# A change to a kernel

A Trainium2 kernel in raw Bass. Each change is traced through the code before it is run; then its result is given, and at the end why.

## The inputs

The reference program's inputs, by name, type and shape:

~~~text
L0_attn_x: float32 [8, 256, 128]
L0_attn_W_q: float32 [128, 128]
L0_attn_W_k: float32 [128, 128]
L0_attn_W_v: float32 [128, 128]
L0_attn_W_o: float32 [128, 128]
L0_ffn_gate_w: float32 [8, 128]
L0_ffn_shared_gate: float32 [256, 128]
L0_ffn_shared_up: float32 [256, 128]
L0_ffn_shared_down: float32 [128, 256]
L0_ffn_r_gate: float32 [8, 256, 128]
L0_ffn_r_up: float32 [8, 256, 128]
L0_ffn_r_down: float32 [8, 128, 256]
~~~

## The kernel

This version passes the check below. Parts that the changes do not touch are left out, as marked.

~~~python
from contextlib import ExitStack
import concourse.bass as bass
from concourse import mybir
from concourse.alu_op_type import AluOpType as ALU
import numpy as np
ACT = mybir.ActivationFunctionType
AX = mybir.AxisListType
F32 = mybir.dt.float32
BF16 = mybir.dt.bfloat16
I32 = mybir.dt.int32
U32 = mybir.dt.uint32
P = 128
D = 128
B, L = 8, 256
H, DH = 16, 8
F = 256
E = 8
N = B * L
TILES = N // P
CHUNK = 4
CHUNKS = TILES // CHUNK
SLOT_TILES = TILES + E - 1
FIRST = (4, 12)
STEP = [(slice(0, f), slice(f, TILES)) for f in FIRST]
BEFORE_RSTD = 3
HELD = 4
SURE = FIRST[1] - (E - 1)
LOADS = [(0, 2), (2, SURE), (SURE, 8), (8, 12), (12, 16), (16, 20), (20, SLOT_TILES)]
HOME = [f + E - 1 for f in FIRST]
PIECES = [(0, 2), (2, 4), (4, 8), (8, 12), (12, 14), (14, TILES)]
LOAD_OF = [k for k, (j0, j1) in enumerate(LOADS) for j in range(j0, j1)]
ROW = D + 1
EPS = 1e-5
KROWS = 64
MCOL = 6 * DH
QUADS = H // 4
def build(nc, x_in, wqkv_in, wo_in, wgate_in, shgu_in, shdn_in, rgu_in, rdn_in, tab_in, tabb_in, out):
    ctx = ExitStack()
    with ctx:
        def sb(name, shape, dt):
            return ctx.enter_context(nc.sbuf_tensor(name, shape, dt))
        def sem(name):
            return ctx.enter_context(nc.semaphore(name))
        def sems(name, n):
            return [sem(f"{name}{i}") for i in range(n)]
# ... lines 46 to 111 left out
        xs_dram = nc.dram_tensor("xs_sorted", (SLOT_TILES * P, ROW), F32, kind="Internal").ap()
        xs_slots = xs_dram.rearrange("(j p) d -> p j d", p=P)
        y_dram = nc.dram_tensor("y_by_token", (N + SLOT_TILES * P, D), F32, kind="Internal").ap()
# ... lines 115 to 134 left out
        bank = [ctx.enter_context(nc.psum_tensor(f"bank{i}", [P, 512], F32)) for i in range(8)]
# ... lines 136 to 140 left out
        def logits_of(n, b):
            s = STEP[n][b]
            return logits_bank[n][b][:, 0:(s.stop - s.start) * E]
        def turned_bank(n, c):
            return bank[2 * n + c % 2]
# ... lines 146 to 149 left out
        ln_stats, ln_rstd, xn_ready = sem("ln_stats"), sem("ln_rstd"), sem("xn_ready")
        xT_filled, xT_copied = sem("xT_filled"), sem("xT_copied")
        lg_filled = sem("lg_filled")
        top_ready, tanh_ready, score_ready, onehot_ready = (sem(n) for n in ("top_ready", "tanh_ready", "score_ready", "onehot_ready"))
# ... lines 154 to 174 left out
            def __init__(self, eng, s):
                self.eng, self.s, self.n = eng, s, 0
            def note(self, ins):
                ins.then_inc(self.s, 1)
                self.n += 1
            def link(self, ins):
                ins.then_inc(self.s, 1)
                self.n += 1
                self.eng.wait_ge(self.s, self.n)
        HH = H // 2
        AHEAD = 5
        def part_at(u, t, q, rows):
            return parts[u][:, t, :, q, :, rows]
        def by_half(a_):
            return a_.rearrange("p (f h d) -> p f h d", f=2, d=DH)
        class Turn:
            def __init__(self, i):
                self.i, self.u, self.v = i, i % 2, 1 - i % 2
                has = lambda k: 0 <= i + k < B
                self.e, self.m, self.pr, self.nx, self.nx2, self.f = (has(k) for k in (0, 1, 2, 3, 4, -1))
            def unit(self, n):
                k = n + H - HH + AHEAD
                b, half, k = (self.i + k // H, k % H // HH, k % HH)
                return (b, half, k) if 0 <= b < B else None
            def early(self, late):
                c = self.i - late - (B - CHUNKS)
                return c if 0 <= c < CHUNKS - 1 else None
        def work_of(name):
            return work[uses.index(name) % 2]
        def st_bank(i, h):
            return (H * i + h) % 3
        def attention(turn):
            for i in range(-2, B + 1):
                turn(Turn(i))
        def routed(turn):
            for j in range(-1, SLOT_TILES + 1):
                turn(j, j % 2, lambda d, j=j: 0 <= j + d < SLOT_TILES)
# ... lines 212 to 214 left out
            def turn_rows(b, half, t):
                u, s = b % 2, slice(t * P, (t + 1) * P)
                sp.wait_ge(part3, 2 * b + t + 1)
                if b >= 2:
                    sp.wait_ge(st_filled, H * (b - 2) + HH * (half + 1))
                sp.dma_start_transpose(
                    qkT[u][:, half, :, :, s].rearrange("p q r s -> p (q r) s"),
                    parts[u][:, t, half].rearrange("p q h c -> p (q h c)")).then_inc(qk_turned[half][u], 16)
            def attention_rows(batches):
                for b in batches:
                    for half in range(2):
                        for t in range(2):
                            turn_rows(b, half, t)
# ... lines 228 to 276 left out
            def ffn_rstd(n, c):
                pool.wait_ge(ln_stats, n * CHUNKS + c + 1)
                s = slice(c * CHUNK, (c + 1) * CHUNK)
                st.link(g.tensor_scalar_add(rstd[:, s], meanvar[:, s, 1], EPS))
                g.tensor_tensor(rstd[:, s], rstd[:, s], neghalf[:, s], ALU.pow).then_inc(ln_rstd, 1)
            def scatter(n, b, tiles):
                pool.wait_ge(slot_ready, 2 * n + b + 1)
                pool.wait_ge(slots_cleared, 16 * (n + 1))
                first = STEP[n][b].start
                done = sum(STEP[m][b].stop - STEP[m][b].start for m in range(n))
                for i in tiles:
                    pool.wait_ge(xs_ready[b], done + i - first + 1)
                    g.indirect_dma_start(
                        xs_dram, bass.IndirectOffsetOnAxis(ap=slot[:, i:i + 1], axis=0), xs[:, i, :], None,
                        bounds_check=SLOT_TILES * P - 1, oob_is_err=False).then_inc(scattered[b], 16)
            def scatter_results(n):
                for j in range(SLOT_TILES):
                    pool.wait_ge(xg_loaded[LOAD_OF[j]], 16 * (n + 1))
                    pool.wait_ge(ys_ready, n * SLOT_TILES + j + 1)
                    g.indirect_dma_start(
                        y_dram, bass.IndirectOffsetOnAxis(ap=xg[:, j, D:ROW].bitcast(U32), axis=0), ys[:, j, :], None,
                        bounds_check=N + SLOT_TILES * P - 1, oob_is_err=False).then_inc(y_scattered[int(j >= HOME[n])], 16)
                    if n == 0:
                        beside_routed(j)
# ... lines 301 to 316 left out
                def split_max(b, half):
                    w, h0 = b % 2, half * HH
                    pool.wait_ge(s_reduced, H * b + HH * half + HH)
                    m = negmax[:, w, :, h0:h0 + HH]
                    mc = [parts[w][:, :, half, 0, :, MCOL + k] for k in range(3)]
                    st.link(g.tensor_copy(mc[0], m))
                    st.link(g.tensor_tensor(mrem[:], m, mc[0], ALU.subtract))
                    st.link(g.tensor_copy(mc[1], mrem[:]))
                    g.tensor_tensor(mc[2], mrem[:], mc[1], ALU.subtract).then_inc(m_split, 1)
                def clear_max_parts():
                    pool.wait_ge(filled["mb"], i + 1)
                    for t in range(2):
                        g.memset(part_at(u, t, 0, slice(MCOL, MCOL + 3)), 0.0)
                def rotate(t):
                    pool.wait_ge(roped, 2 * (i + 2) + t + 1)
                    g.tensor_tensor(rot[:, t, :], rc[:, t, :], rs[:, t, :], ALU.add).then_inc(rotated, 1)
                def remainder(t):
                    pool.wait_ge(part1, 2 * (i + 2) + t + 1)
                    for q in range(2):
                        cols = slice(q * D, (q + 1) * D)
                        ins = g.tensor_tensor(by_half(rem[:, t, cols]), by_half(rot[:, t, cols]), part_at(u, t, q, slice(2 * DH, 3 * DH)), ALU.subtract)
                    ins.then_inc(rem_ready, 1)
                def third(t):
                    pool.wait_ge(part2, 2 * (i + 2) + t + 1)
                    for q, at in ((0, 3), (1, 0)):
                        ins = g.tensor_tensor(
                            part_at(u, t, q, slice(at * DH, (at + 1) * DH)), by_half(rem[:, t, q * D:(q + 1) * D]),
                            part_at(u, t, q, slice(5 * DH, 6 * DH)), ALU.subtract)
                    ins.then_inc(part3, 1)
                def values(t):
                    vs = vstage[:, v, t, :].rearrange("p (f s g d) -> p f s g d", f=2, s=2, g=4)
                    vd = vx[v][:, t].rearrange("p (f s g) c -> p f s g c", f=2, s=2)
                    for k in range(2):
                        ins = g.tensor_copy(vd[:, :, k, :, k * DH:(k + 1) * DH], vs[:, :, k])
                    if t == 1:
                        ins.then_inc(vx_ready, 1)
                def inverse_std():
                    pool.wait_ge(a_stats, i + 4)
                    st.link(g.tensor_scalar_add(rstd2[:, v, :], meanvar2[:, v, :, 1], EPS))
                    g.tensor_tensor(rstd2[:, v, :], rstd2[:, v, :], neghalf[:, 0:2], ALU.pow).then_inc(a_rstd, 1)
                def normalise_rows(t):
                    pool.wait_ge(a_rstd, i + 4)
                    g.tensor_scalar(xn2[:, v, t, :], x[:, 2 * (i + 3) + t, :], meanvar2[:, v, t, 0:1], rstd2[:, v, t:t + 1],
                                    ALU.subtract, ALU.mult).then_inc(a_xn, 1)
                def spread_values():
                    pool.wait_ge(emptied["qkv1"], i + 2)
                    if i >= 1:
                        pool.wait_ge(pv_done, 8 * i)
                    values(0)
                    values(1)
# ... lines 367 to 410 left out
            def beside_routed(j):
                if j == 13:
                    turn(Turn(-3), "deviation")
                if j == 15:
                    turn(Turn(-2), "deviation")
# ... lines 416 to 423 left out
        def _(act):
            a = nc.scalar
            def copy_chunk(n, c):
                act.wait_ge(xT_filled, n * CHUNKS + c + 1)
                a.copy(xnT[:, c * 512:(c + 1) * 512], turned_bank(n, c)[:]).then_inc(xT_copied, 1)
            def tanh(n, b):
                act.wait_ge(top_ready, 2 * n + b + 1)
                a.activation(tanh_half[:, STEP[n][b]], top[:, STEP[n][b]], ACT.Tanh, scale=0.5).then_inc(tanh_ready, 1)
            def scale(n, b, tiles):
                act.wait_ge(score_ready, 2 * n + b + 1)
                for i in tiles:
                    a.activation(xs[:, i, 0:D], xn[:, i, :], ACT.Copy, scale=score[:, i:i + 1]).then_inc(xs_ready[b], 1)
            def silu(n, c):
                act.wait_ge(sg_filled, n * CHUNKS + c + 1)
                if n * CHUNKS + c:
                    act.wait_ge(sh_ready, n * CHUNKS + c)
                for k in range(2):
                    ins = a.activation(sgate[:, k, :], gate_bank[k][:], ACT.Silu)
                    ins.then_inc(ssilu, 1)
# ... lines 443 to 449 left out
                    scale(n, 0, range(FIRST[0]))
                    tanh(n, 1)
                    silu(n, 0)
                    scale(n, 1, range(FIRST[0], 10))
                    silu(n, 1)
                    scale(n, 1, range(10, TILES))
                    silu(n, 2)
                else:
                    scale(n, 0, range(HELD, FIRST[1]))
                    silu(n, 1)
                    copy_chunk(n, CHUNKS - 1)
                    tanh(n, 1)
                    silu(n, 2)
                    scale(n, 1, range(FIRST[1], TILES))
                silu(n, 3)
                r = n * SLOT_TILES
                def copy_gT(j):
                    act.wait_ge(gT_filled, r + j + 1)
                    a.copy(xgT[:, j % 2, :], gT_bank[j % 2][:, 0:P]).then_inc(gT_copied, 1)
                def turn(j, u, has):
                    if has(1):
                        act.wait_ge(gu_filled, r + j + 2)
                        if r + j + 1 >= 2:
                            act.wait_ge(rh_ready, r + j)
                        a.activation(rsg[:, 1 - u, :], gu_bank[1 - u][:, 0:F], ACT.Silu).then_inc(rsilu, 1)
                    if has(3):
                        copy_gT(j + 3)
                    if has(0):
                        act.wait_ge(hT_filled, r + j + 1)
                        if r + j >= 2:
                            act.wait_ge(ry_filled, r + j - 1)
                        a.copy(rhT[:, u, :, :].rearrange("p k s -> p (k s)"), hT_bank[:, 0:2 * P]).then_inc(hT_copied, 1)
                    if n == 0 and j >= 21 and j < 23:
                        attention_turn(Turn(-2), j - 21)
                copy_gT(0)
                copy_gT(1)
                routed(turn)
            def attention_turn(T, piece=None):
                i, u, v = T.i, T.u, T.v
                def exponentials(h):
                    act.wait_ge(st_filled, 16 * i + h + 1)
                    if i >= 1 or h >= 8:
                        act.wait_ge(pv_done, 8 * i + h // 2 - 3)
                    a.activation(probs[:, h % 8, :], stbank[st_bank(i, h)][:], ACT.Exp, scale=float(DH) ** -0.5).then_inc(exp_done, 1)
                def copy_queries(name):
                    w, seq, half = (u, i, 1) if name == "mb" else (v, i + 1, 0)
                    act.wait_ge(filled[name], seq + 1)
                    a.copy(qkT[w][:, half, 0].rearrange("p r s -> p (r s)"), work_of(name)[:].bitcast(BF16)).then_inc(emptied[name], 1)
                def part(t, rows, src, into, ready, done):
                    act.wait_ge(ready, 2 * (i + 2) + t + 1)
                    if ready is rotated and i >= 0:
                        act.wait_ge(filled["mb"], i + 1)
                    for q in range(2):
                        part_of = by_half(src[:, t, q * D:(q + 1) * D])
                        dst = part_at(u, t, q, slice(0, MCOL)).rearrange("p f h (s d) -> p f h s d", s=6)[:, :, :, into[q], :]
                        ins = a.copy(dst, part_of.unsqueeze(3).to_broadcast([P, 2, HH, rows, DH]))
                    ins.then_inc(done, 1)
                def copy_turned():
                    act.wait_ge(filled["xT"], i + 4)
                    a.copy(xnT2[:, v, :], work_of("xT")[:, 0:L]).then_inc(emptied["xT"], 1)
                first = lambda t: part(t, 3, rot, (slice(0, 6, 2), slice(1, 4)), rotated, part1)
                second = lambda t: part(t, 2, rem, (slice(1, 6, 4), slice(4, 6)), rem_ready, part2)
                if piece is not None:
                    first(piece)
                    return
                if i == -2:
                    second(0)
                    second(1)
                    copy_turned()
                    return
                for n in range(H):
                    if T.e:
                        exponentials(n)
                    if i == -1 and n == 10:
                        a.activation(table_use[:, 1:2], neghalf[:, 0:1], ACT.Exp)
                    if n == 2 and T.f:
                        act.wait_ge(pv_done, 8 * i)
                        a.copy(pvs[:].rearrange("p f s -> p (f s)"), pvbank[:]).then_inc(pv_copied, 1)
                    if i == B and n == 4:
                        silu(1, 0)
                    if n == 4 and T.pr:
                        first(0)
                    if n == 6 and T.pr:
                        first(1)
                    if n == 7 and T.pr:
                        second(0)
                    if n == (8 if i == -1 else 9) and T.pr:
                        second(1)
                    if n == 8 and T.f:
                        act.wait_ge(filled["oT"], i)
                        a.copy(oT[:], work_of("oT")[:, 0:L]).then_inc(emptied["oT"], 1)
                    if n == 12 and T.m:
                        copy_queries("ma")
                    if n == 13 and T.nx and i >= 0:
                        copy_turned()
                    if i == B - 1 and n == 13:
                        tanh(1, 0)
                    if i == B and n == 0:
                        a.activation(table_use[:, 2:3], neghalf[:, 0:1], ACT.Silu)
                        scale(1, 0, range(HELD))
            act.wait_ge(consts_set, 2)
            a.activation(table_use[:, 0:1], neghalf[:, 0:1], ACT.Silu)
            for u in range(2):
                a.copy(parts[u][:].bitcast(F32).rearrange("p t f q h c -> p (t f q h c)"), zero[:].to_broadcast([P, 2048])).then_inc(buffers_cleared, 1)
            ffn(0)
            attention(attention_turn)
            ffn(1)
        @block.vector
        def _(dve):
            v_ = nc.vector
            st = Steps(dve, dve_step)
            def normalise(o_, x_, mv, r_):
                return v_.tensor_scalar(o_, x_, mv, r_, ALU.subtract, ALU.mult)
            def moments(n, c):
                if n == 0:
                    dve.wait_ge(x_loaded[c], 16)
                else:
                    dve.wait_ge(emptied["wo"], 2 * c + 2)
                for i in range(c * CHUNK, (c + 1) * CHUNK):
                    ins = v_.bn_stats(stats[:, i, :], x[:, i, :])
                st.link(ins)
                for i in range(c * CHUNK, (c + 1) * CHUNK):
                    ins = v_.bn_aggr(meanvar[:, i, :], stats[:, i, :])
                ins.then_inc(ln_stats, 1)
            def normalise_chunk(n, c):
                dve.wait_ge(ln_rstd, n * CHUNKS + c + 1)
                for i in range(c * CHUNK, (c + 1) * CHUNK):
                    ins = normalise(xn[:, i, :], x[:, i, :], meanvar[:, i, 0:1], rstd[:, i:i + 1])
                    ins.then_inc(xn_ready, 1)
            def copy_chunk(n, c):
                dve.wait_ge(xT_filled, n * CHUNKS + c + 1)
                v_.tensor_copy(xnT[:, c * 512:(c + 1) * 512], turned_bank(n, c)[:]).then_inc(xT_copied, 1)
            def choose(n, b):
                s = STEP[n][b]
                w = s.stop - s.start
                dve.wait_ge(lg_filled, 2 * n + b + 1)
                lg = logits_of(n, b).rearrange("p (i e) -> p i e", e=E)
                lg_all = lambda a_: a_[:, s].unsqueeze(2).to_broadcast([P, w, E])
                v_.tensor_reduce(top[:, s], lg, AX.X, ALU.max).then_inc(top_ready, 1)
                dve.wait_ge(top_ready, 2 * n + b + 1)
                st.link(v_.tensor_tensor(is_top[:, s, :], lg, lg_all(top), ALU.is_equal))
                em8 = eminus8.unsqueeze(1).to_broadcast([P, w, E])
                st.link(v_.tensor_tensor(is_top[:, s, :], is_top[:, s, :], em8, ALU.mult))
                st.link(v_.tensor_reduce(first_top[:, s], is_top[:, s, :], AX.X, ALU.min))
                st.link(v_.tensor_tensor(onehot[:, s, :], em8, lg_all(first_top), ALU.is_equal))
                v_.tensor_copy(onehotb[:, s, :], onehot[:, s, :]).then_inc(onehot_ready, 1)
            def weigh(n, b):
                s = STEP[n][b]
                dve.wait_ge(tanh_ready, 2 * n + b + 1)
                v_.tensor_scalar(score[:, s], tanh_half[:, s], 0.5, 0.5, ALU.mult, ALU.add).then_inc(score_ready, 1)
            def place(n, b):
                s = STEP[n][b]
                w = s.stop - s.start
                by_tile = lambda a_: a_.unsqueeze(1).to_broadcast([P, w, E])
                by_e = lambda a_, k: a_.unsqueeze(1).to_broadcast([P, E, k])
                flat = lambda a_: a_.rearrange("p s e -> p (s e)")
                dve.wait_ge(rank_filled, 2 * n + b + 1)
                ranks = rank.rearrange("p (i e) -> p i e", e=E)
                if b == 0:
                    count = ranks[:, FIRST[n], :].unsqueeze(1).unsqueeze(3).to_broadcast([P, 2, E, 16])
                    st.link(v_.tensor_tensor(over[:], count, limits.unsqueeze(2).to_broadcast([P, 2, E, 16]), ALU.is_ge))
                    st.link(v_.tensor_reduce(pages[:, 1:3, :], over[:], AX.X, ALU.add))
                    st.note(v_.tensor_tensor(moved[:, 0, :, E:2 * E], pages_to_start[:, :, E:2 * E], by_e(pages[:, 1, :], E), ALU.mult))
                    st.link(v_.tensor_tensor(moved[:, 1], pages_to_start, by_e(flat(pages[:, 1:3, :]), 2 * E), ALU.mult))
                    st.link(v_.tensor_reduce(starts[:, 1:3, :], moved[:], AX.X, ALU.add))
                    st.note(v_.scalar_tensor_tensor(out=limit[:, 1:3, :], in0=pages[:, 1:3, :], scalar=float(P), in1=starts[:, 1:3, :], op0=ALU.mult, op1=ALU.add))
                else:
                    count = ranks[:, TILES, :].unsqueeze(2).to_broadcast([P, E, 16])
                    st.link(v_.tensor_tensor(over[:, 0], count, limits[:, 1, :].unsqueeze(1).to_broadcast([P, E, 16]), ALU.is_ge))
                    st.link(v_.tensor_reduce(pages[:, 3, :], over[:, 0], AX.X, ALU.add))
                    st.link(v_.tensor_tensor(moved[:, 1], pages_to_start, by_e(flat(pages[:, 2:4, :]), 2 * E), ALU.mult))
                    st.link(v_.tensor_reduce(starts[:, 3, :], moved[:, 1], AX.X, ALU.add))
                    st.note(v_.scalar_tensor_tensor(out=limit[:, 3, :], in0=pages[:, 3, :], scalar=float(P), in1=starts[:, 3, :], op0=ALU.mult, op1=ALU.add))
                lo = 1 + b
                st.note(v_.tensor_tensor(further[:], starts[:, lo + 1, :], starts[:, lo, :], ALU.subtract))
                st.link(v_.tensor_tensor(slot8[:, s, :], ranks[:, s, :], by_tile(starts[:, lo, :]), ALU.add))
                st.link(v_.tensor_tensor(past[:, s, :], slot8[:, s, :], by_tile(limit[:, lo, :]), ALU.is_ge))
                st.link(v_.tensor_tensor(past[:, s, :], past[:, s, :], by_tile(further[:]), ALU.mult))
                st.link(v_.tensor_tensor(slot8[:, s, :], slot8[:, s, :], past[:, s, :], ALU.add))
                st.link(v_.tensor_tensor(slot8[:, s, :], slot8[:, s, :], onehot[:, s, :], ALU.mult))
                st.link(v_.tensor_reduce(slotf[:, s], slot8[:, s, :], AX.X, ALU.add))
                v_.tensor_copy(slot[:, s], slotf[:, s]).then_inc(slot_ready, 1)
            def find_experts(n):
                st.link(v_.tensor_tensor(ended[:], flat_limit.unsqueeze(1).to_broadcast([1, SLOT_TILES, 3 * E]),
                                         tile_row[0:1, :].unsqueeze(2).to_broadcast([1, SLOT_TILES, 3 * E]), ALU.is_le))
                st.link(v_.tensor_reduce(expertf[:], ended[:], AX.X, ALU.add))
                st.link(v_.tensor_copy(expert[:], expertf[:]))
                v_.tensor_scalar(expert[:], expert[:], E - 1, None, ALU.bitwise_and).then_inc(expert_ready, 1)
            flat_limit = limit[0:1, 1:4, :].rearrange("p s e -> p (s e)")
            def shared_hidden(n, c):
                k0 = n * CHUNKS + c
                dve.wait_ge(ssilu, 2 * k0 + 2)
                if k0 >= 2:
                    dve.wait_ge(sy_filled, k0 - 1)
                for k in range(2):
                    dve.wait_ge(su_filled, 2 * k0 + k + 1)
                    ins = v_.tensor_tensor(sh[:, c % 2, k, :], sgate[:, k, :], up_bank[k][:], ALU.mult)
                ins.then_inc(sh_ready, 1)
            def ffn(n):
                def shared_add(c):
                    dve.wait_ge(sy_filled, n * CHUNKS + c + 1)
                    s = slice(c * CHUNK, (c + 1) * CHUNK)
                    xc = x[:, s, :].rearrange("p i d -> p (i d)")
                    v_.scalar_tensor_tensor(out=xc, in0=down_bank[:], scalar=0.5, in1=xc, op0=ALU.mult, op1=ALU.add).then_inc(sy_added, 1)
# ... lines 654 to 685 left out
                def turn(j, u, has):
                    if has(1):
                        dve.wait_ge(rsilu, r + j + 2)
                        if r + j >= 1:
                            dve.wait_ge(hT_filled, r + j)
                        v_.tensor_tensor(rh[:, 1 - u, :], rsg[:, 1 - u, :], gu_bank[1 - u][:, F:2 * F], ALU.mult).then_inc(rh_ready, 1)
                    if has(-1):
                        dve.wait_ge(ry_filled, r + j)
                        v_.tensor_copy(ys[:, j - 1, :], ry_bank[:, 0:D]).then_inc(ys_ready, 1)
                    if n == 0:
                        beside_routed(j)
# ... lines 697 to 700 left out
            def add_experts(n, k):
                i0, i1 = PIECES[k]
                if i0 == 0:
                    dve.wait_ge(sy_added, CHUNKS * (n + 1))
                dve.wait_ge(y_loaded[k], 16 * (n + 1))
                v_.scalar_tensor_tensor(out=x[:, i0:i1, :], in0=yg[:, i0:i1, :], scalar=0.5, in1=x[:, i0:i1, :],
                                        op0=ALU.mult, op1=ALU.add).then_inc(ffn_added, i1 - i0)
            def turn(T, piece=None):
                i, u, v = T.i, T.u, T.v
                def copy_queries(name):
                    w, seq, half = (u, i, 1) if name == "mb" else (v, i + 1, 0)
                    dve.wait_ge(filled[name], seq + 1)
                    v_.tensor_copy(qkT[w][:, half, 0].rearrange("p r s -> p (r s)"), work_of(name)[:].bitcast(BF16)).then_inc(emptied[name], 1)
                def maxima(b, half, k):
                    w, h0 = b % 2, half * HH
                    dve.wait_ge(s_filled, H * b + HH * half + k + 1)
                    v_.tensor_reduce(negmax[:, w, :, h0 + k], sbank[(h0 + k) % 2][:].rearrange("p (t s) -> p t s", t=2),
                                     AX.X, ALU.max, negate=True).then_inc(s_reduced, 1)
# ... lines 719 to 734 left out
                        dve.wait_ge(vx_ready, i + 1)
                    v_.tensor_copy(vstage[:, u, t, :], bk[:, 2 * D:3 * D]).then_inc(emptied[name], 1)
                def tile(t, w=1):
                    return x[:, bass.ds(t, w), :].rearrange("p a d -> p (a d)")
                def moments_of(k, w):
                    dve.wait_ge(ffn_added, 2 * (i + k) + 2)
                    for t in range(2):
                        ins = v_.bn_stats(stats2[:, t, :], tile(2 * (i + k) + t))
                    st.link(ins)
                    for t in range(2):
                        ins = v_.bn_aggr(meanvar2[:, w, t, :], stats2[:, t, :])
                    ins.then_inc(a_stats, 1)
                def divide():
                    dve.wait_ge(filled["back"], i)
                    bk = work_of("back")[:]
                    st.link(v_.reciprocal(rden[:], bk.rearrange("p (x c) -> p x c", x=16)[:, :, 16:18]))
                    bk = bk.rearrange("p (x g c) -> p x g c", x=4, g=4)
                    ov = oatt[:].rearrange("p t (f s g d) -> p (t f) s g d", f=2, s=2, g=4)
                    rv = rden[:].rearrange("p (x g) s -> p x g s", x=4)
                    for k in range(2):
                        ins = v_.tensor_tensor(ov[:, :, k], bk[:, :, :, k * DH:(k + 1) * DH],
                                               rv[:, :, :, k].unsqueeze(3).to_broadcast([P, 4, 4, DH]), ALU.mult)
                    ins.then_inc(emptied["back"], 1)
                def normalise_batch():
                    dve.wait_ge(a_rstd, i + 4)
                    for t in range(2):
                        ins = normalise(xn2[:, v, t, :], tile(2 * (i + 3) + t), meanvar2[:, v, t, 0:1], rstd2[:, v, t:t + 1])
                        ins.then_inc(a_xn, 1)
                def add_attention():
                    dve.wait_ge(filled["wo"], i)
                    v_.tensor_tensor(tile(2 * (i - 1), 2), work_of("wo")[:, 0:L], tile(2 * (i - 1), 2), ALU.add).then_inc(emptied["wo"], 1)
                def copy_turned():
                    dve.wait_ge(filled["xT"], i + 4)
                    v_.tensor_copy(xnT2[:, v, :], work_of("xT")[:, 0:L]).then_inc(emptied["xT"], 1)
                if piece == "rows":
                    add_experts(0, i + 3)
                    moments_of(3, v)
                    return
                if piece == "normalise":
                    normalise_batch()
                    return
                if piece == "turned":
                    copy_turned()
                    return
                def rotate(t):
                    dve.wait_ge(roped, t + 1)
                    v_.tensor_tensor(rot[:, t, :], rc[:, t, :], rs[:, t, :], ALU.add).then_inc(rotated, 1)
                def remainder(t):
                    dve.wait_ge(part1, t + 1)
                    for q in range(2):
                        cols = slice(q * D, (q + 1) * D)
                        ins = v_.tensor_tensor(by_half(rem[:, t, cols]), by_half(rot[:, t, cols]), part_at(u, t, q, slice(2 * DH, 3 * DH)), ALU.subtract)
                    ins.then_inc(rem_ready, 1)
                def third(t):
                    dve.wait_ge(part2, t + 1)
                    for q, at in ((0, 3), (1, 0)):
                        ins = v_.tensor_tensor(
                            part_at(u, t, q, slice(at * DH, (at + 1) * DH)), by_half(rem[:, t, q * D:(q + 1) * D]),
                            part_at(u, t, q, slice(5 * DH, 6 * DH)), ALU.subtract)
                    ins.then_inc(part3, 1)
                if piece == "rope":
                    rope(0)
                    return
                if piece == "rotate":
                    rotate(0)
                    rope(1)
                    return
                if piece == "rotate on":
                    rotate(1)
                    return
                if piece == "remainder":
                    remainder(0)
                    return
                if i == -2:
                    remainder(1)
                    third(0)
                    third(1)
                    return
                if i == -1:
                    rope(0)
                    rope(1)
                for n in range(H):
                    if T.unit(n):
                        maxima(*T.unit(n))
                    if i == 0 and n == 9:
                        add_experts(0, 3)
                    if n == 13 and 0 <= i <= 1:
                        add_experts(0, i + 4)
                    if n == (4 if i == B - 1 else 10) and T.early(1) is not None:
                        normalise_chunk(1, T.early(1))
                    if i == B - 1 and n == 4:
                        copy_chunk(1, 0)
                        copy_chunk(1, 1)
                    if i == B - 1 and n == 6:
                        copy_chunk(1, 2)
                    if i == B - 1 and n == 11:
                        choose(1, 0)
                    if i == B - 1 and n == 14:
                        weigh(1, 0)
                        place(1, 0)
                    if n == 15 and T.early(0) is not None:
                        moments(1, T.early(0))
                    if i == -1 and n == 10:
                        add_experts(0, 2)
                        moments_of(3, v)
                    if n == 2 and T.pr and i >= 0:
                        rope(0)
                    if n == 4 and T.pr and i >= 0:
                        rope(1)
                    if n == (4 if i == B else 7) and T.f:
                        divide()
                    if i == B and n == 5:
                        shared_hidden(1, 0)
                    if n == 5 and T.e:
                        copy_queries("mb")
                    if n == 12 and T.f:
                        add_attention()
                    if n == 15 and i == -1:
                        copy_turned()
                    if n == 15 and T.nx2:
                        moments_of(4, u)
            def beside_routed(j):
                if j == 15:
                    turn(Turn(-3), "rows")
                if j == 16:
                    turn(Turn(-2), "rows")
                if j == 17:
                    turn(Turn(-3), "normalise")
                if j == 18:
                    turn(Turn(-3), "turned")
                if j == 19:
                    turn(Turn(-2), "rope")
                if j == 20:
                    turn(Turn(-2), "rotate")
                if j == 21:
                    turn(Turn(-2), "rotate on")
                    turn(Turn(-2), "normalise")
                if j == 22:
                    turn(Turn(-2), "remainder")
            st.note(v_.memset(moved[:, 0, :, 0:E], 0.0))
            st.link(v_.memset(xg[:], 0.0))
            moments(0, 0)
            dve.wait_ge(tab_loaded, 32)
            v_.tensor_copy(xg[:, :, D].bitcast(I32), spare_no).then_inc(slots_set, 1)
            v_.tensor_copy(spare[:], spare_no)
            v_.tensor_copy(xs[:, :, D].bitcast(I32), token_no)
            ffn(0)
            attention(turn)
            ffn(1)
        @block.tensor
        def _(pe):
            t_ = nc.tensor
            def mm(o_, l, r, start=True, stop=True, **k):
                return t_.matmul(o_, l, r, start=start, stop=stop, **k)
            def turn_chunk(n, c):
                pe.wait_ge(xn_ready, (n * CHUNKS + c + 1) * CHUNK)
                if c >= 2:
                    pe.wait_ge(xT_copied, n * CHUNKS + c - 1)
                for i in range(CHUNK):
                    ins = t_.transpose(turned_bank(n, c)[:, i * P:(i + 1) * P], xn[:, c * CHUNK + i, :], ident)
                ins.then_inc(xT_filled, 1)
            def logits(n, c):
                if n == 0 and c == 0:
                    pe.wait_ge(gate_loaded, 16)
                pe.wait_ge(xT_copied, n * CHUNKS + c + 1)
                b = int(c * CHUNK >= FIRST[n])
                for i in range(c * CHUNK, (c + 1) * CHUNK):
                    at = (i - STEP[n][b].start) * E
                    ins = mm(logits_of(n, b)[:, at:at + E], xnT[:, i * P:(i + 1) * P], wgate[:])
                if (c + 1) * CHUNK == STEP[n][b].stop:
                    ins.then_inc(lg_filled, 1)
            def count(n, b):
                pe.wait_ge(onehot_ready, 2 * n + b + 1)
                if b:
                    pe.wait_ge(slot_ready, 2 * n + 1)
                oh = onehotb[:]
                s = STEP[n][b]
                mm(rank[:, s.start * E:s.stop * E], upper, oh[:, s, :].rearrange("p i e -> p (i e)"), start=(b == 0), stop=False, skip_group_check=True)
                for i in range(s.start, s.stop):
                    w = TILES - i
                    ins = mm(rank[:, (i + 1) * E:].rearrange("p (i e) -> p i e", e=E), onesb,
                             oh[:, i:i + 1, :].to_broadcast([P, w, E]), start=False, stop=(i == s.stop - 1), skip_group_check=True)
                ins.then_inc(rank_filled, 1)
            def shared_gate(n, c, halves=range(2)):
                k0 = n * CHUNKS + c
                if k0:
                    pe.wait_ge(ssilu, 2 * k0)
                for k in halves:
                    ins = mm(gate_bank[k][:], shgu[:, k * P:(k + 1) * P], xnT[:, c * 512:(c + 1) * 512])
                if k:
                    ins.then_inc(sg_filled, 1)
            def shared_up(n, c):
                k0 = n * CHUNKS + c
                if k0:
                    pe.wait_ge(sh_ready, k0)
                for k in range(2):
                    mm(up_bank[k][:], shgu[:, F + k * P:F + (k + 1) * P], xnT[:, c * 512:(c + 1) * 512]).then_inc(su_filled, 1)
            def shared_down(n, c):
                k0 = n * CHUNKS + c
                pe.wait_ge(sh_ready, k0 + 1)
                if k0:
                    pe.wait_ge(sy_added, k0)
                for i in range(CHUNK):
                    for k in range(2):
                        ins = mm(down_bank[:, i * P:(i + 1) * P], sh[:, c % 2, k, i * P:(i + 1) * P], shdn[:, k, :],
                                 start=(k == 0), stop=(k == 1))
                ins.then_inc(sy_filled, 1)
            def ffn(n):
                if n == 0:
                    pe.wait_ge(tab_loaded, 32)
                    turn_chunk(n, 0)
                    logits(n, 0)
                    turn_chunk(n, 1)
                    logits(n, 1)
                    count(n, 0)
                    turn_chunk(n, 2)
                    turn_chunk(n, 3)
                    logits(n, 2)
                    logits(n, 3)
                    pe.wait_ge(shw_loaded, 32)
                    shared_gate(n, 0, [0])
                    count(n, 1)
                    shared_gate(n, 0, [1])
                    shared_up(n, 0)
                    shared_gate(n, 1)
                    shared_up(n, 1)
                    shared_down(n, 0)
                    shared_gate(n, 2)
                else:
                    shared_gate(n, 1)
                    shared_up(n, 1)
                    pe.wait_ge(emptied["wo"], B)
                    shared_down(n, 0)
                    turn_chunk(n, CHUNKS - 1)
                    logits(n, CHUNKS - 1)
                    shared_down(n, 1)
                    count(n, 1)
                    shared_gate(n, 2)
                shared_up(n, 2)
                if n == 0:
                    shared_down(n, 1)
                shared_gate(n, 3)
                shared_up(n, 3)
                shared_down(n, 2)
                pe.wait_ge(expert_ready, n + 1)
                pe.load(expert_regs, expert[0:1, :])
                experts = [t_.snap(r_, min_val=0, max_val=E - 1) for r_ in expert_regs]
                shared_down(n, 3)
                r = n * SLOT_TILES
                if n == 0:
                    pe.wait_ge(rw_loaded, 32)
                def turn_g(j):
                    if j < 2 or LOAD_OF[j] != LOAD_OF[j - 1]:
                        pe.wait_ge(xg_loaded[LOAD_OF[j]], 16 * (n + 1))
                    if r + j >= 2:
                        pe.wait_ge(gT_copied, r + j - 1)
                    t_.transpose(gT_bank[j % 2][:, 0:P], xg[:, j, 0:D], ident).then_inc(gT_filled, 1)
                def turn(j, u, has):
                    if has(1):
                        pe.wait_ge(gT_copied, r + j + 2)
# ... lines 995 to 1023 left out
            def attention_turn(T, piece=None):
                i, u, v = T.i, T.u, T.v
                def work_bank(name):
                    at = uses.index(name)
                    for back in range(2, 3 * len(uses), 2):
                        before_ = uses[(at - back) % len(uses)]
                        seq = i - (back - at + len(uses) - 1) // len(uses) + lag[before_]
                        if 0 <= seq < B:
                            pe.wait_ge(emptied[before_], seq + 1)
                            break
                    return work_of(name)
                def turn_parts(name):
                    w, half = (u, 1) if name == "mb" else (v, 0)
                    to = work_bank(name)[:].bitcast(BF16)
                    for pair in range(4):
                        for t in range(2):
                            at = (2 * pair + t) * P
                            ins = t_.transpose(to[:, at:at + P], parts[w][:, t, half, 0, 2 * pair:2 * pair + 2, :].rearrange("p a c -> p (a c)"), identb)
                    ins.then_inc(filled[name], 1)
                def scores(b, half, k):
                    at = H * b + HH * half + k
                    if k == 0:
                        pe.wait_ge(qk_turned[half][b % 2], 32 * (b // 2 + 1))
                    if at >= 2:
                        pe.wait_ge(s_reduced, at - 1)
                def score_part(b, half, k, t):
                    rows, at = slice(k % 2 * KROWS, (k % 2 + 1) * KROWS), H * b + HH * half + k
                    ins = mm(sbank[at % 2][:, t * L:(t + 1) * L], qkT[b % 2][rows, half, 0, k // 2, t * P:(t + 1) * P], qkT[b % 2][rows, half, 1, k // 2, :])
                    if t:
                        ins.then_inc(s_filled, 1)
                def scores_t(h):
                    if h % HH == 0:
                        pe.wait_ge(emptied[("ma", "mb")[h // HH]], i + 1)
                    if H * i + h >= 3:
                        pe.wait_ge(exp_done, H * i + h - 2)
                def score_t_part(h, k):
                    rows, half, r = slice(h % 2 * KROWS, (h % 2 + 1) * KROWS), h // HH, h % HH // 2
                    ins = mm(stbank[st_bank(i, h)][:, k * L:(k + 1) * L], qkT[u][rows, half, 1, r, k * P:(k + 1) * P], qkT[u][rows, half, 0, r, :])
                    if k:
                        ins.then_inc(st_filled, 1)
                def values(b, m):
                    if m == 0:
                        pe.wait_ge(vx_ready, b + 1)
                        if b >= 1:
                            pe.wait_ge(pv_copied, b)
                    pe.wait_ge(exp_done, H * b + 2 * m + 2)
                    f_, s2 = m // 4, m // 2 % 2
                    for c in range(2):
                        for h in (2 * m, 2 * m + 1):
                            g = h % 4
                            ins = mm(pvbank[32 * g:32 * g + 32, f_ * L:(f_ + 1) * L], vx[b % 2][:, c, h, :],
                                     probs[:, h % 8, c * L:(c + 1) * L], start=(s2 == 0 and c == 0), stop=(s2 == 1 and c == 1))
                    ins.then_inc(pv_done, 1)
                def project(t):
                    w = work_bank(f"qkv{t}")
                    if t == 0:
                        pe.wait_ge(emptied["xT"], i + 3)
                    mm(w[:, 0:3 * D], xnT2[:, u, t * P:(t + 1) * P], wqkv[:]).then_inc(filled[f"qkv{t}"], 1)
                def turn_back():
                    w = work_bank("back")
                    pe.wait_ge(pv_copied, i)
                    for c in range(4):
                        ins = t_.transpose(w[:, c * P:(c + 1) * P], pvs[:, c % 2, (c // 2) * P:(c // 2 + 1) * P], ident)
                    ins.then_inc(filled["back"], 1)
                def turn_out():
                    w = work_bank("oT")
                    pe.wait_ge(emptied["back"], i)
                    for t in range(2):
                        ins = t_.transpose(w[:, t * P:(t + 1) * P], oatt[:, t, :], ident)
                    ins.then_inc(filled["oT"], 1)
                def project_out():
                    w = work_bank("wo")
                    pe.wait_ge(emptied["oT"], i)
                    for t in range(2):
                        ins = mm(w[:, t * P:(t + 1) * P], oT[:, t * P:(t + 1) * P], wo[:])
                    ins.then_inc(filled["wo"], 1)
                def turn_normalised():
                    w = work_bank("xT")
                    pe.wait_ge(a_xn, 2 * (i + 3) + 2)
                    for t in range(2):
                        ins = t_.transpose(w[:, t * P:(t + 1) * P], xn2[:, v, t, :], ident)
                    ins.then_inc(filled["xT"], 1)
                if piece == "rows":
                    turn_normalised()
                    return
                if piece == "project":
                    project(0)
                    project(1)
                    return
                if i == -2:
                    turn_normalised()
                    return
                if i == -1:
                    project(0)
                    project(1)
                for n in range(H):
                    unit = T.unit(n)
                    if unit:
                        scores(*unit)
                        score_part(*unit, 0)
                    if T.e:
                        scores_t(n)
                        score_t_part(n, 0)
                    if unit:
                        score_part(*unit, 1)
                    if T.e:
                        score_t_part(n, 1)
                    if i == B - 1 and n == 4:
                        for c in range(2):
                            pe.wait_ge(s_reduced, H * B)
                            turn_chunk(1, c)
                    if i == B - 1 and n == 7:
                        turn_chunk(1, 2)
                    if i == B - 1 and n in (8, 10, 11):
                        logits(1, (8, 10, 11).index(n))
                    if i == B - 1 and n == 14:
                        count(1, 0)
                    if i == B and n == 4:
                        pe.wait_ge(exp_done, H * B)
                        shared_gate(1, 0)
                    if i == B and n == 6:
                        pe.wait_ge(pv_copied, B)
                        shared_up(1, 0)
                    if n in (0, 2) and T.f:
                        values(i - 1, 6 + n // 2)
                    if n in (1, 3) and T.pr and i >= 0:
                        project(n // 2)
                    if n == 5 and T.e:
                        pe.wait_ge(m_split, 2 * i + 2)
                        turn_parts("mb")
                    if n == 6 and T.e:
                        values(i, 0)
                    if n in (6, 8, 10, 12, 14) and T.e:
                        values(i, n // 2 - 2)
                    if n == (4 if i == B else 7) and T.f:
                        turn_back()
                    if n == 9 and T.f:
                        turn_out()
                    if n == 11 and T.f:
                        project_out()
                    if n == 13 and T.m:
                        pe.wait_ge(m_split, 2 * (i + 1) + 1)
                        turn_parts("ma")
                    if n == (15 if i == -1 else 14) and T.nx:
                        turn_normalised()
            expert_regs = [pe.alloc_register(f"expert{k}") for k in range(SLOT_TILES)]
            ffn(0)
            for s_ in (gT_copied, rh_ready, hT_copied, ys_ready):
                pe.wait_ge(s_, SLOT_TILES)
            attention(attention_turn)
            ffn(1)
TAB_COLS = P + 4 * DH + 4 * E + 2 * E * E + E + SLOT_TILES + TILES + SLOT_TILES
TABB_COLS = 3 * P
def tables():
    f = np.float32
    freqs = np.exp((-np.log(10000.0)).astype(f) * np.arange(0, DH, 2, dtype=f) / f(DH)).astype(f)
    angle = (np.arange(L, dtype=f)[:, None] * freqs).astype(f)
    by_tile = lambda a: a.reshape(2, P, DH).transpose(1, 0, 2).reshape(P, 2 * DH)
    cos = by_tile(np.repeat(np.cos(angle), 2, axis=1))
    sin = by_tile(np.stack([-np.sin(angle), np.sin(angle)], axis=-1))
    row = lambda a: np.tile(np.asarray(a, f).reshape(1, -1), (P, 1))
    ones = np.ones((E, E))
    tab = np.concatenate([np.eye(P, dtype=f), cos, sin, row([np.arange(1, 17) * P, np.arange(16) * P + 1]),
                          row(P * np.concatenate([np.triu(ones, 1), np.tril(ones, -1)], axis=1)), row(np.arange(E) - E),
                          row(np.arange(SLOT_TILES) * P), np.arange(N, dtype=f).reshape(P, TILES), N + np.arange(SLOT_TILES * P, dtype=f).reshape(-1, P).T], axis=1)
    tabb = np.concatenate([np.eye(P), np.triu(np.ones((P, P)), 1), np.ones((P, P))], axis=1)
    return np.ascontiguousarray(tab, f), tabb
def kernel(L0_attn_x, L0_attn_W_q, L0_attn_W_k, L0_attn_W_v, L0_attn_W_o, L0_ffn_gate_w, L0_ffn_shared_gate,
           L0_ffn_shared_up, L0_ffn_shared_down, L0_ffn_r_gate, L0_ffn_r_up, L0_ffn_r_down):
    import ml_dtypes
    import concourse.bacc as bacc
    from concourse.bass_utils import run_bass_kernel_spmd as run
    tab, tabb = tables()
    cols = lambda *a: np.concatenate([np.transpose(w) for w in a], axis=1)
    two = np.concatenate([np.transpose(L0_ffn_r_gate, (2, 0, 1)), np.transpose(L0_ffn_r_up, (2, 0, 1))], axis=2)
    arrays = {
        "x": np.reshape(np.transpose(np.reshape(L0_attn_x, (TILES, P, D)), (1, 0, 2)), (P, TILES * D)),
        "wqkv": cols(L0_attn_W_q, L0_attn_W_k, L0_attn_W_v),
        "wo": np.transpose(L0_attn_W_o),
        "wgate": np.transpose(L0_ffn_gate_w),
        "shgu": cols(L0_ffn_shared_gate, L0_ffn_shared_up),
        "shdn": np.transpose(np.reshape(np.transpose(L0_ffn_shared_down), (2, P, D)), (1, 0, 2)),
        "rgu": np.reshape(two, (D, E * 2 * F)),
        "rdn": np.reshape(np.transpose(np.reshape(L0_ffn_r_down, (E, D, 2, P)), (3, 0, 2, 1)), (P, E * 2 * D)),
        "tab": tab,
        "tabb": tabb.astype(ml_dtypes.bfloat16),
    }
    arrays = {k: np.ascontiguousarray(v) for k, v in arrays.items()}
    nc = bacc.Bacc("TRN2", target_bir_lowering=False, num_devices=1)
    aps = [nc.dram_tensor("in_" + k, v.shape, mybir.dt.from_np(v.dtype), kind="ExternalInput").ap() for k, v in arrays.items()]
    out = nc.dram_tensor("out_x", (P, TILES * D), F32, kind="ExternalOutput").ap()
    build(nc, *aps, out)
    r = run(nc, [{"in_" + k: v for k, v in arrays.items()}], core_ids=[0])
    return np.reshape(np.transpose(np.reshape(r.results[0]["out_x"], (P, TILES, D)), (1, 0, 2)), (B, L, D))
~~~

## The check

Each version is built for the chip and then run in the instruction-level simulator with its race detector on. The run must end, and the outputs must be finite and agree with the reference within bounds. A version can fail by a data race, a semaphore race, a deadlock, NaN or inf, wrong values, a read of memory that it has not written, or a refusal by the build. The simulator fills memory that was never written with NaN and refuses most reads of bytes that still belong to an earlier tile.

## Change 1, to the kernel above

~~~diff
--- before.py
+++ after.py
@@ -542,7 +542,7 @@
                         copy_queries("ma")
                     if n == 13 and T.nx and i >= 0:
                         copy_turned()
-                    if i == B - 1 and n == 13:
+                    if i == B - 1 and n == 11:
                         tanh(1, 0)
                     if i == B and n == 0:
                         a.activation(table_use[:, 2:3], neghalf[:, 0:1], ACT.Silu)
@@ -827,9 +827,9 @@
                         copy_chunk(1, 1)
                     if i == B - 1 and n == 6:
                         copy_chunk(1, 2)
-                    if i == B - 1 and n == 11:
+                    if i == B - 1 and n == 9:
                         choose(1, 0)
-                    if i == B - 1 and n == 14:
+                    if i == B - 1 and n == 13:
                         weigh(1, 0)
                         place(1, 0)
                     if n == 15 and T.early(0) is not None:
@@ -1132,11 +1132,11 @@
                         for c in range(2):
                             pe.wait_ge(s_reduced, H * B)
                             turn_chunk(1, c)
-                    if i == B - 1 and n == 7:
+                    if i == B - 1 and n == 6:
                         turn_chunk(1, 2)
-                    if i == B - 1 and n in (8, 10, 11):
-                        logits(1, (8, 10, 11).index(n))
-                    if i == B - 1 and n == 14:
+                    if i == B - 1 and n in (7, 8, 9):
+                        logits(1, n - 7)
+                    if i == B - 1 and n == 13:
                         count(1, 0)
                     if i == B and n == 4:
                         pe.wait_ge(exp_done, H * B)
~~~

### Trace

1. Diff in order.
   - ACT: `tanh(1, 0)` moves from n=13 to n=11 of turn 7 (`top`, `tanh_half`, `top_ready`, `tanh_ready`).
   - DVE: `choose(1, 0)` moves from 11 to 9 (logits bank, `top`, `onehot`, `lg_filled`, `onehot_ready`).
   - DVE: `weigh`/`place` move from 14 to 13 (`rank`, `slot`).
   - PE: `turn_chunk(1, 2)` moves from 7 to 6 (`bank[2]`).
   - PE: `logits(1, 0..2)` move from 8, 10, 11 to 7, 8, 9 (`logits_bank[1][0]`, `xnT`).
   - PE: `count(1, 0)` moves from 14 to 13 (`rank`).

2. Does PE hang at `turn_chunk(1, 2)`? It needs `xn_ready` ≥ 28 and `xT_copied` ≥ 4+2-1 = 5. DVE at n=4 runs `normalise_chunk(1, 2)` (early(1) = 7-1-4 = 2), then `copy_chunk(1, 0)` and `copy_chunk(1, 1)`, fed by the PE transposes of its n=4. Nothing in that chain needs PE n=6. Writing `bank[2]` overwrites chunk 0, and count 5 says chunk 0 is copied.

3. Do the later links cycle?
   - `logits(1, 2)` at PE n=9 waits for `xT_copied` ≥ 7, from DVE n=6, which needs `xT_filled` ≥ 7 from PE n=6 and, before it, `filled["mb"]` from PE n=5.
   - DVE n=7 `divide` needs PE n=7 `turn_back`.
   - `choose` at DVE n=9 needs `lg_filled` ≥ 3, from PE n=9: (2+1)*4 = 12 = STEP[1][0].stop.
   - ACT n=11 `tanh` needs `top_ready` ≥ 3.
   - DVE n=12 needs `filled["wo"]` ≥ 7, from PE n=11.
   - PE n=13 `count` needs `onehot_ready` ≥ 3; DVE n=13 then needs `tanh_ready` and `rank_filled`, both 3.

   Every link listed here points backward, so no deadlock appears among them.

4. Where is `logits_bank[1][0]`? Its definition is left out, so count what can hold it. Attention uses two `sbank`, three `stbank`, one `pvbank` and two `work` banks: all eight. Score rows, transposed scores and PV each cover 2*L = 512 columns. `turn_chunk(1, 0/1)` waits for `s_reduced` ≥ 128, which fits banks 2 and 3 being the finished score banks. Chunk 2 fills all of bank 2 until DVE n=6, and no wait before the first old logits (n=8) covered that copy. Bank 3, `turned_bank(1, 1)`, is therefore the natural home; the other banks still carry attention.

5. Is bank 3 free when `logits(1, 0)` writes it at the new n=7? Its own wait is `pe.wait_ge(xT_copied, n * CHUNKS + c + 1)` = 5: only chunk 0 is copied. Chunk 1, bank 3, is drained by `copy_chunk(1, 1)`, whose increment is the sixth. Whether another wait supplies the sixth must be tested.

6. At the old n=8, `scores_t(8)` ran first: h % 8 == 0, so `pe.wait_ge(emptied[("ma", "mb")[h // HH]], i + 1)` waits for `emptied["mb"]` ≥ 8. DVE increments that in `copy_queries("mb")` at n=5, after both n=4 copies. The skill's ScalarE/VectorE/GpSimdE strict FIFO makes this cover chunk 1's copy.

7. At n=7, h % 8 = 7, so that branch is skipped. The other PE waits from n=5 on:
   - `m_split` ≥ 16 rests on `s_reduced` ≥ 128, before n=4.
   - `vx_ready` ≥ 8 and `pv_copied` ≥ 7 come from V staging and ACT's n=2 copy.
   - `exp_done` 115 to 117 rests on ACT, `st_filled` and `pv_done`.
   - `xn_ready` 28 precedes the copies.
   - `xT_copied` 5 stops one instruction short.

   None carries chunk 1's copy. The matmul writes columns 0:32 of a bank that DVE may still be reading across 512 columns. The Trainium skill's PSUM page says a TensorE write and a VectorE access to one bank and quadrant must be kept apart by semaphore.

8. If the logits sat instead in the `work` bank that held "mb", the skipped `emptied["mb"]` wait would have been its guard too. Moving the write to n=7 exposes it equally.

9. The remaining moves. `tanh` at 11 still has its `top_ready` wait. `logits(1, 1)` at n=8 needs `xT_copied` ≥ 6, and it now follows the `emptied["mb"]` wait. `count` waits for `onehot_ready`, after `choose` has read the logits.

10. Forecast: the waits admit no cycle. The fault expected first is an unordered access between `copy_chunk(1, 1)` reading bank 3 and `logits(1, 0)` writing it. The placement is inferred, since its line is unseen; wrong values could follow on some schedules, but the race detector should come first.

Verdict before the run: it fails with a data race (chance of passing: 9 in 100).

### Result

The version failed with a data race.

~~~text
PsumBankConflict: PSUM bank conflict (core 0): PE WRITE(bank3) and the earlier DVE READ(bank3) both use PSUM bank 3, partitions 0-31, and nothing orders them: the earlier instruction is DVE instruction #471 and engine PE is only synchronized with DVE instructions through #470.
Prior Instruction I-2839 : DVE TensorCopy wait:S[xT_filled]>=6 out=[dt.float32@xnT_set+512:[[2048, 128], [1, 512]]] in=[dt.float32@bank3_set:[[512, 128], [1, 512]]]  update:S[xT_copied]++1
Current Instruction I-5424 :  PE Matmult wait:S[xT_copied]>=5 out=[dt.float32@bank3_set:[[512, 128], [1, 8]]] in=[dt.float32@wgate_set:[[8, 128], [1, 8]], dt.float32@xnT_set:[[2048, 128], [1, 128]]] start_tensor_calc=True stop_tensor_calc=True tile_size=(128, 128) tile_position=(0, 0) 
~~~

## Trying a fix

Step 5 found it: PE's bank3 matmul waits for `xT_copied` >= 5, while DVE #471, the bank3 copy, supplies increment six; PE knows only #470. `logits(1, 0)` at n=7 needs count six; a wait there keeps the earlier schedule, and the later chunks already wait for six and seven.

~~~diff
--- before.py
+++ after.py
@@ -1136,4 +1136,6 @@
                         turn_chunk(1, 2)
                     if i == B - 1 and n in (7, 8, 9):
+                        if n == 7:
+                            pe.wait_ge(xT_copied, CHUNKS + 2)
                         logits(1, n - 7)
                     if i == B - 1 and n == 13:
~~~

CHUNKS + 2 is six, the increment of `copy_chunk(1, 1)`, so DVE has finished reading bank 3 before PE writes it. Both copies stand at DVE n=4 and their transposes at PE n=4, so the wait points backward and adds no cycle. The remaining risk is the unseen bank of `rank`, written by `count` at n=13, and other left-out users of the moved steps; the printed waits make a second fault unlikely. Chance of passing: 87 in 100.

The patched version passed the check.

The run confirms that six increments of `xT_copied` order the bank's reader before its writer, though it was not made on a chip. It does not test the moved hunks one by one. The patch cures the fault and keeps every move. By the printed waits, putting that call back at n=8, behind the wait of `scores_t(8)`, would also order the two; that was not run. The forecast's remark on `rank` guessed at a left-out line.

## Why change 1 failed

The Trainium skill's PSUM page supplies the rule: two engines on one bank and quadrant must be ordered by semaphore. Before the change, the `emptied["mb"]` wait of `scores_t(8)` did it. If a TensorE write and a VectorE read overlap on a chip, the page gives `PSUM_COLLISION`, status 1004 and wrong read data. Without overlap, a write first would corrupt chunk 1's turned columns. No chip run shows it.

The trace in hindsight. The forecast was right, and for the right cause. Steps 5 to 7 decided it.

One number in step 7 is off. It says "`exp_done` 115 to 117"; `values(7, 0)` at n=6 waits for 16*7+0+2 = 114, so the range is 114 to 117. The conclusion is unaffected.

Step 7's "None carries chunk 1's copy" also leaves out the `emptied` wait that `work_bank` adds in `turn_parts("mb")`, whose name depends on the unseen `uses`. The race message settles that it does not help.

Step 4 inferred bank 3 from the printed lines, since the definition is left out; the message confirms it and settles step 8's alternative. The patched version passed, so no second fault showed behind the first.

To carry over. When an instruction moves earlier in an engine's turn, list the waits of its old neighbours that it now precedes, and check whether the waits that still stand before it, its own included, cover every earlier access by another engine to the bank and quadrants it writes, not only the source of its operand.
